# A change to a kernel

A Trainium2 kernel in raw Bass. Each change is traced through the code before it is run; then its result is given, and at the end why.

## The inputs

From the reference program:

~~~python
kernel_name = 'mk_conv_preact_d4_conv_nchw256_r4_29c0bb'
~~~

The reference program's inputs, by name, type and shape:

~~~text
x: float32 [16, 64, 16, 16]
L0_conv_od1_ca: float32 [16, 64]
L0_conv_od1_fs: float32 [64, 16]
L0_conv_od1_fc: float32 [64, 16]
L0_conv_od1_ff: float32 [64, 16]
L0_conv_od1_fw: float32 [64, 16]
L0_conv_od1_sp: float32 [1, 64, 3, 3]
L0_conv_od1_W: float32 [64, 64]
L0_conv_bn1_g: float32 [64]
L0_conv_bn1_b: float32 [64]
L0_conv_bn1_m: float32 [64]
L0_conv_bn1_v: float32 [64]
L0_conv_od2_ca: float32 [16, 64]
L0_conv_od2_fs: float32 [64, 16]
L0_conv_od2_fc: float32 [64, 16]
L0_conv_od2_ff: float32 [128, 16]
L0_conv_od2_fw: float32 [128, 16]
L0_conv_od2_sp: float32 [1, 64, 3, 3]
L0_conv_od2_W: float32 [128, 64]
L0_conv_bn2_g: float32 [128]
L0_conv_bn2_b: float32 [128]
L0_conv_bn2_m: float32 [128]
L0_conv_bn2_v: float32 [128]
L0_conv_proj_w: float32 [64, 128]
L0_conv_bn3_g: float32 [64]
L0_conv_bn3_b: float32 [64]
L0_conv_bn3_m: float32 [64]
L0_conv_bn3_v: float32 [64]
L0_conv_ca_w1: float32 [4, 64]
L0_conv_ca_w2: float32 [64, 4]
L0_conv_sa_w: float32 [1, 2, 7, 7]
L1_conv_Wk: float32 [64, 64]
L1_conv_bk: float32 [64]
L1_conv_Wq: float32 [64, 64]
L1_conv_bq: float32 [64]
L1_conv_Wv: float32 [64, 64]
L1_conv_bv: float32 [64]
L1_conv_Wr: float32 [64, 64]
L1_conv_br: float32 [64]
L1_conv_w_dw: float32 [64, 2]
L2_conv_W3: float32 [64, 64, 3, 3]
L2_conv_W1: float32 [64, 64]
L2_conv_b: float32 [64, 8]
L3_conv_w_qk: float32 [128, 64]
L3_conv_qk_g: float32 [128]
L3_conv_qk_b: float32 [128]
L3_conv_qk_m: float32 [128]
L3_conv_qk_v: float32 [128]
L3_conv_w_v: float32 [64, 64]
L3_conv_v_g: float32 [64]
L3_conv_v_b: float32 [64]
L3_conv_v_m: float32 [64]
L3_conv_v_v: float32 [64]
L3_conv_w_pe: float32 [64, 1, 5, 5]
L3_conv_pe_g: float32 [64]
L3_conv_pe_b: float32 [64]
L3_conv_pe_m: float32 [64]
L3_conv_pe_v: float32 [64]
L3_conv_w_proj: float32 [64, 64]
L3_conv_pr_g: float32 [64]
L3_conv_pr_b: float32 [64]
L3_conv_pr_m: float32 [64]
L3_conv_pr_v: float32 [64]
~~~

## The kernel

This version passes the check below. Parts that the changes do not touch are left out, as marked.

~~~python
from contextlib import ExitStack
import numpy as np
import concourse.bass as bass
from concourse import mybir
P = 128
C = 64
NB = 16
NP = NB // 2
W = 16
HW = W * W
CH = NP // 2
NG = NP // 2
GB = 2 * NG
NK = HW // P
HEADS = 8
HD = C // HEADS
AREA = 4
AP_ = HW // AREA
NT = NP * AREA
# ... lines 20 to 36 left out
    at, out = 0, {}
# ... lines 38 to 40 left out
    return out, at
PE_ROWS = 4
# ... lines 43 to 49 stand in the diff
    return jj if s == 0 else 2 + 2 * jj + s - 1
CHAIN = ([("norm", 0)] + [(n, 0) for n in ("ctx", "gate", "taps", "conv", "spread")] + [("y1",)]
         + [(n, 1) for n in ("ctx", "gate", "taps", "conv", "spread")]
         + [("y2", 0), ("y3", 0), ("y2", 1), ("y3", 1), ("mlp1",), ("mlp2",), ("h4T", 0), ("h4T", 1), ("conv7",),
            ("add", 0), ("add", 1)]
         + [("norm", 1), ("in1", 0), ("in1", 1), ("pyramid",), ("levels", 0), ("levels", 1), ("levels_T", 0),
            ("levels_T", 1), ("scores1", 0), ("scores1", 1), ("mix", 0), ("mix", 1), ("out1", 0), ("out1", 1)]
         + [("norm", 2), ("het", 0), ("het", 1)])
LAG = 3
def pos_step(j):
    return 3 if j + 1 < CH else 2
SCHEDULE = []
# ... lines 62 to 68 left out
TAIL = [("y2", 0, 1), ("mlp1", 0), ("mlp2", 0), ("y2", 1, 1), ("h4T", 0, 0), ("y3", 0, 1), ("h4T", 1, 0), ("y3", 1, 1), ("conv7", 0),
        ("mlp1", 1), ("mlp2", 1), ("add", 0, 0), ("add", 1, 0), ("h4T", 0, 1), ("h4T", 1, 1), ("norm", 1, 0), ("in1", 0, 0),
        ("conv7", 1), ("in1", 1, 0), ("add", 0, 1), ("add", 1, 1), ("pyramid", 0), ("norm", 1, 1)]
first, beyond = SCHEDULE.index(TAIL[0]), SCHEDULE.index(("levels", 0, 0))
assert sorted(SCHEDULE[first:beyond]) == sorted(TAIL)
SCHEDULE[first:beyond] = TAIL
del SCHEDULE[SCHEDULE.index(("norm", 2, 0)):]
# ... lines 76 to 82 stand in the diff
    def __getitem__(self, at):
        t = at[self.axis]
        g = (t.start if isinstance(t, slice) else t) // NG
        local = slice(t.start - NG * g, t.stop - NG * g) if isinstance(t, slice) else t - NG * g
        return self.groups[g][at[:self.axis] + (local,) + at[self.axis + 1:]]
def program(nc, x_in, const_in, weight_in, param_in, out):
# ... lines 89 to 97 left out
    with ExitStack() as ctx:
# ... lines 99 to 102 left out
        psum = ctx.enter_context(nc.psum_tensor("psum", [P, 8 * 512], F32))
        def bank(n, a=0, b=512):
            return psum[:, n * 512 + a:n * 512 + b]
        X = sb("X", NP * HW).rearrange("p (t n) -> p t n", t=NP)
# ... lines 107 to 121 left out
        v_pad = sb("v_pad", NP * 400).rearrange("p (t y x) -> p t y x", t=NP, y=20)
# ... lines 123 to 145 left out
        pe_w, pe4_w = sm(25), sm(10)
        km_s, km_t = sm(HG), sm(HG)
# ... lines 148 to 151 left out
        AREA_COLS = 33300
        region = sb("region", AREA_COLS)
        used = [0]
        def take(cols):
            used[0] += cols
            assert used[0] <= AREA_COLS, used[0]
            return region[:, used[0] - cols:used[0]]
# ... lines 159 to 166 left out
        used[0] = 0
# ... lines 168 to 180 left out
        used[0] = 0
# ... lines 182 to 188 left out
        q1 = xn1
        e_l = [pairs(), pairs(), ek]
# ... lines 191 to 212 stand in the diff
        stored = [sem(f"stored{r}") for r in range(4)]
        v4_ready = [sem(f"v4_ready{r}") for r in range(2)]
        names = ("half_ready pad_ready bn_ve_ready bn_pow_ready bias_ready bn_ready row_ready zero_ready zero3_ready diag_ready pe4_ready "
                 "xmean_ready y1_mm h1_ready y2_mm h2_ready y3_mm h3_ready max_ready mean_ready mlp1_mm mlp1_ready "
                 "mlp2_mm cag_tanh cag_ready h4_ready h4T_mm sT_part sT_ready conv7_mm map3_ready map3_mm  "
                 "k_mm  kbias_ready ek_ready ekT_mm ekT_ready xT_mm xT_ready vT_mm vT_ready qT_mm ql_ready "
# ... lines 219 to 225 stand in the diff
        (half_ready, pad_ready, bn_ve_ready, bn_pow_ready, bias_ready, bn_ready, row_ready, zero_ready, zero3_ready, diag_ready, pe4_ready,
         xmean_ready, y1_mm, h1_ready, y2_mm, h2_ready, y3_mm, h3_ready, max_ready, mean_ready, mlp1_mm, mlp1_ready,
         mlp2_mm, cag_tanh, cag_ready, h4_ready, h4T_mm, sT_part, sT_ready, conv7_mm, map3_ready, map3_mm,
         k_mm, kbias_ready, ek_ready, ekT_mm, ekT_ready, xT_mm, xT_ready, vT_mm, vT_ready, qT_mm, ql_ready,
# ... lines 230 to 236 stand in the diff
            [sem(f"{n}{i + 1}") for i in range(2)] for n in (
                "ctx_mm", "ctx_ready", "gate_mm", "gate_tanh", "gate_ready", "dyn_ready", "taps_mm", "taps_ready", "map_mm", "map_ready",
# ... lines 239 to 244 left out
        ring = {"bulk": [0, 1, 2, 3, 4, 5], "small": [6, 7]}
        claimed = {"bulk": 0, "small": 0}
        reader = {}
        where = {}
        def claim(pe, key, sem_of_reader, value, kind="bulk"):
            n = ring[kind][claimed[kind] % len(ring[kind])]
            claimed[kind] += 1
            if n in reader:
                pe.wait_ge(*reader[n])
            reader[n] = (sem_of_reader, value)
            where[key] = n
            return n
        block = ctx.enter_context(nc.Block())
        @block.tensor
        def _(pe):
            mm, tr = nc.tensor.matmul, nc.tensor.transpose
            def group_means(l, g, kind="small"):
                if l == 2 and g == 0:
                    kind = "bulk"
                pe.wait_ge(gn_mv[g], NG * (l + 1))
                if l == 0:
                    pe.wait_ge(pairavg_loaded, 16)
                n = claim(pe, ("gn", l, g), gn_coef[g], l + 1, kind)
                mm(bank(n, 0, 8), cst("pairavg"), mv[l][:, 4 * g:4 * g + 4, :].rearrange("p t s -> p (t s)"),
                   start=True, stop=True).then_inc(gn_avg[g], 1)
# ... lines 270 to 288 left out
            def tap_sums(i, g):
                src = conv_in[i][0]
# ... lines 291 to 452 left out
            def context_out(t):
# ... lines 454 to 456 left out
                for b in range(2):
                    half = slice(C * b, C * b + C)
# ... lines 459 to 469 left out
            def out_product(t):
# ... lines 471 to 473 left out
                for b in range(2):
                    half = slice(C * b, C * b + C)
                    last = mm(bank(n, 0, HW)[half, :], mix2[half, t, 0:C], q1[half, t, :], start=True, stop=True,
                              tile_position=(C * b, C * b))
                last.then_inc(y1out_mm, 1)
# ... lines 479 to 505 left out
            def het(jj, g, first, beyond):
                j = 2 * g + jj
                pe.wait_ge(xn_ready[g], 2 * NG + 2 * jj + 2)
                for tap in range(first, beyond):
                    dy, dx = divmod(tap, 3)
                    for b, p in QUADRANTS:
                        rows = slice(C * b, C * b + C)
                        last = mm(bank(where[("het", j, b)], 0, HW)[C * p:C * p + C, :], hetW[rows, tap, :],
                                  xn_pad[rows, 2 * j + p, dy:dy + W, dx:dx + W], start=False, stop=(tap == 8),
# ... lines 515 to 522 stand in the diff
                mm(bank(n), wt("qW"), xn3[:, 2 * j:2 * j + 2, :].rearrange("p t n -> p (t n)"), start=True, stop=True)\
                    .then_inc(q3_mm, 1)
            def keys_values3(j, kind):
                pe.wait_ge(xn_ready[j // 2], 3 * NG + 2 * (j % 2) + 2)
                at_k = claim(pe, ("k3", j), *((k3_ready, j) if j else (km_ready, HG)), "M")
                at_v = claim(pe, ("v3", j), v3_ready, j + 1, kind)
                src = xn3[:, 2 * j:2 * j + 2, :].rearrange("p t n -> p (t n)")
                for b in range(2):
                    own, other = (slice(C * s, C * s + C) for s in (b, 1 - b))
                    mm(bank(at_v)[other, :], wt("vW")[own, own], src[own, :], start=True, stop=True,
                       tile_position=(C * b, C * (1 - b)))
                    last = mm(bank(at_k)[own, :], wt("kW")[own, own], src[own, :], start=True, stop=True,
                              tile_position=(C * b, C * b))
                last.then_inc(kv3_mm, 1)
            def block3_v(t, kind):
                pe.wait_ge(v3_ready, t // 2 + 1)
                pe.wait_ge(twice_ready, 2 * (t + 1))
                n = claim(pe, ("va", t), va_ready, 2 * t + 2, kind)
                for a in range(AREA):
                    last = tr(bank(n, a * 128, (a + 1) * 128), v_twice[:, (4 * t + a) % 8, :, :].rearrange("p r m -> p (r m)"),
                              ident)
                last.then_inc(va_mm, 1)
# ... lines 545 to 551 stand in the diff
                              v4[:, j % 2, c, :, :, dx:dx + W], start=(dx == 0), stop=(dx == 4),
                              tile_position=(0, 32 * c))
                if dx == 4:
                    last.then_inc(pe_mm, 1)
            def scores3(t):
                j = t // 2
                if t % 2 == 0:
                    pe.wait_ge(q3_ready, j + 1)
                    pe.wait_ge(km_ready, HG * (j + 1))
# ... lines 561 to 571 left out
            def probs_T(w):
                pe.wait_ge(e3_ready, w + 1)
                n = claim(pe, ("e3T", w), e3T_ready, w + 1, "S" if w in (NT - 3, NT - 1) else "T")
                for q in range(4):
                    last = tr(bank(n, q * 128, (q + 1) * 128), e3[:, w % NE, q * 128:(q + 1) * 128], ident)
                last.then_inc(e3T_mm, 1)
            def values3(w):
                pe.wait_ge(e3T_ready, w + 1)
                t, r = divmod(w, 4)
# ... lines 581 to 587 stand in the diff
                        h = 4 * hh + 2 * hp
                        at = (2 * a2 + hp) * 128
                        for c in range(2):
# ... lines 591 to 611 stand in the diff
                     "mlp2": channel_mlp2, "h4T": tokens4, "conv7": conv7, "add": add0, "in1": in1, "pyramid": pyramid,
                     "levels": levels1, "levels_T": levels_T, "scores1": scores1, "mix": mix1, "out1": out1, "het_x": het_x,
                     "het": het, "start3": start3}
            for name, *at in SCHEDULE:
# ... lines 616 to 649 stand in the diff
            small_n = [0]
            stats_at = {}
# ... lines 652 to 669 left out
            def gn_variance(l, g):
                dve.wait_ge(gn_avg[g], l + 1)
                dve.wait_ge(gn_mv[g], NG * (l + 1))
                n = where[("gn", l, g)]
                avg = bank(n, 0, 8).rearrange("p (t s) -> p t s", t=4)
                c = slice(4 * g, 4 * g + 4)
                step(v.tensor_tensor(gn_d[l][:, c], mv[l][:, c, 0], avg[:, :, 0], ALU.subtract))
                step(v.tensor_tensor(gn_d2[l][:, c], gn_d[l][:, c], gn_d[l][:, c], ALU.mult))
                v.scalar_tensor_tensor(out=gn_ve[l][:, c], in0=gn_d2[l][:, c], scalar=GN_EPS, in1=avg[:, :, 1],
                                       op0=ALU.add, op1=ALU.add).then_inc(gn_var[g], 1)
            def gn_coefs(l, g):
                dve.wait_ge(gn_pow[g], l + 1)
                n = where[("gn", l, g)]
                avg = bank(n, 0, 8).rearrange("p (t s) -> p t s", t=4)
                c = slice(4 * g, 4 * g + 4)
                v.scalar_tensor_tensor(out=gn_nb[l][:, c], in0=avg[:, :, 0], scalar=-1.0, in1=gn_rs[l][:, c],
                                       op0=ALU.mult, op1=ALU.mult).then_inc(gn_coef[g], 1)
            def gn_apply(l, t, dst):
                dve.wait_ge(gn_coef[t // NG], l + 1)
                src = X[:, t, :]
                if len(dst.shape) == 3:
                    src = src.rearrange("p (y x) -> p y x", y=W)
                v.tensor_scalar(dst, src, gn_rs[l][:, t:t + 1], gn_nb[l][:, t:t + 1], ALU.mult, ALU.add)\
                    .then_inc(xn_ready[t // NG], 1)
            dve.wait_ge(param_loaded, 16)
            v.tensor_scalar(bn_ve, par("v"), 1e-5, None, ALU.add).then_inc(bn_ve_ready, 1)
# ... lines 696 to 700 left out
            def norm(l, g):
                if l == 0:
                    for t in range(NG * g, NG * (g + 1)):
                        gn_stats(0, t, x_loaded[t // 2], 16)
                    gn_aggr(0, g)
                    gn_variance(0, g)
                    gn_coefs(0, g)
                    c = slice(NG * g, NG * (g + 1))
                    v.tensor_tensor(xmean[:, c], gn_d[0][:, c], gn_rs[0][:, c], ALU.mult).then_inc(xmean_ready, 1)
                    for t in range(NG * g, NG * (g + 1)):
                        gn_apply(0, t, xn0[:, t, W:W + HW])
                elif l == 1 and g == 0:
                    map_sums(0, 1)
                    gn_variance(1, 0)
                    map_sums(1, 1)
                    mean4(1)
                    gn_coefs(1, 0)
                    for t in range(NG):
                        gn_apply(1, t, xn1[:, t, :])
                elif l == 1:
                    later_norm(1, g, lambda t: xn1[:, t, :])
                elif l == 2:
                    gn_variance(2, g)
                else:
                    dve.wait_ge(y1out_mm, NP)
                    later_norm(3, g, lambda t: xn3[:, t, :])
# ... lines 727 to 880 left out
            def mixing(j):
# ... lines 882 to 900 left out
                for t in ts:
                    dve.wait_ge(cw_mm, t + 1)
                    dve.wait_ge(dve_small, at[t])
                    v.scalar_tensor_tensor(out=mix2[:, t, 0:C], in0=bank(where[("cw", t)], 0, C),
                                           scalar=krec[:, t:t + 1], in1=mix[:, t, 0:C],
                                           op0=ALU.mult, op1=ALU.add).then_inc(mix_ready, 1)
            def add_out1(t):
                dve.wait_ge(y1out_mm, t + 1)
                v.scalar_tensor_tensor(out=X[:, t, :], in0=bank(where[("y1out", t)], 0, HW), scalar=w0br,
                                       in1=X[:, t, :], op0=ALU.add, op1=ALU.add).then_inc(x_ready[1], 1)
# ... lines 911 to 933 left out
            def stats3(jj, g):
                j = 2 * g + jj
                for t in (2 * j, 2 * j + 1):
                    gn_stats(3, t, x_ready[2], t + 1)
                gn_aggr(3, g, jj)
# ... lines 939 to 973 stand in the diff
                v.tensor_reduce(smax[:, w, :], src, X_AXIS, ALU.max).then_inc(smax_ready, 1)
            def softmax_in(w):
                src = bank(where[("s", w)]).rearrange("p (h m) -> p h m", h=HEADS)
                dve.wait_ge(smax_ready, w + 1)
                if w >= NE:
                    dve.wait_ge(e3_ready, w - NE + 1)
                v.tensor_tensor(s_sub[:, w % NE, :].rearrange("p (h m) -> p h m", h=HEADS), src,
                                smax[:, w, :].unsqueeze(2).broadcast_to([P, HEADS, AP_]), ALU.subtract)\
                    .then_inc(ssub_ready, 1)
            def normalise(t):
                dve.wait_ge(o_mm, 4 * (t + 1))
                if t >= 2:
                    dve.wait_ge(oT_mm, t - 1)
                src = bank(where[("o", t)], 0, AREA * 72).rearrange("p (g h e) -> p g h e", g=4, h=HEADS)
                v.reciprocal(orec[:, t, :, :], src[:, :, :, 8]).then_inc(orec_ready, 1)
                dve.wait_ge(orec_ready, t + 1)
                v.tensor_tensor(ob[:, t % 2, :, :].rearrange("p a (b h d) -> p (a b) h d", b=2, h=HEADS), src[:, :, :, 0:8],
                                orec[:, t, :, :].unsqueeze(3).broadcast_to([P, 4, HEADS, HD]), ALU.mult)\
# ... lines 992 to 998 stand in the diff
                                       in1=acc[:, t % 4, :], op0=ALU.add, op1=ALU.add).then_inc(opp_ready, 1)
            def add_out3(t):
                dve.wait_ge(y3out_mm, t + 1)
                dve.wait_ge(xt_ready, t + 1)
                if t >= 4:
                    dve.wait_ge(stored[t % 4], 32 * (t // 4))
                v.scalar_tensor_tensor(out=yout[:, t % 4, :], in0=bank(where[("y3out", t)], 0, HW),
                                       scalar=bn_s[:, BNPR:BNPR + 1], in1=X[:, t, :], op0=ALU.mult, op1=ALU.add)\
                    .then_inc(yout_ready, 1)
            steps = {"norm": norm, "ctx": context, "gate": gates, "spread": map_input,
                     "later_weights": later_weights, "y3": pool_max, "mlp1": channel_mlp1, "mlp2": channel_gate, "h4T": tokens4,
                     "conv7": conv7, "add": add0, "in1": in1, "levels": levels1, "scores1": scores1, "mix": mix1,
                     "out1": out1, "apply": apply2, "stats3": stats3, "start3": first_keys}
# ... lines 1012 to 1044 stand in the diff
            def gates(i, g):
                act.wait_ge(gate_mm[i], g + 1)
                n_gates = (4, 6)[i]
                a.activation((gate1, gate2)[i][:, :, NG * g:NG * (g + 1)],
                             bank(where[("gate", i, g)], 0, n_gates * NG).rearrange("p (k t) -> p k t", k=n_gates),
                             ACT.Tanh, scale=0.5).then_inc(gate_tanh[i], 1)
            def taps_out(i, g):
                act.wait_ge(taps_mm[i], g + 1)
                a.activation(taps_x[i][g][:, :, 1:1 + W], bank(where[("taps", i, g)], 0, HW).rearrange("p (y x) -> p y x", y=W),
                             ACT.Copy).then_inc(taps_ready[i], 1)
            def input_gate(i, g):
                for t in range(NG * g, NG * (g + 1)):
                    act.wait_ge(map_mm[i], t + 1)
                    a.activation(sp_map[i][:, t, :], bank(where[("map", i, t)], 0, HW), ACT.Tanh,
                                 scale=0.5).then_inc(map_ready[i], 1)
            def silu1(g):
                act.wait_ge(dyn_ready[0], 3 * (g + 1))
                for t in range(NG * g, NG * (g + 1)):
                    act.wait_ge(y1_mm, t // 2 + 1)
                    q = t % 2
                    a.activation(h1[:, t, W:W + HW], bank(where[("y1", t // 2)], q * HW, (q + 1) * HW), ACT.Silu,
                                 scale=sa1[:, 0, t:t + 1], bias=bn_t[:, BN1:BN1 + 1], accum_out=hsum1[:, t:t + 1])\
                        .then_inc(h1_ready, 1)
            def silu2(jj, g):
                act.wait_ge(dyn_ready[1], 3 * (g + 1))
                for t in (4 * g + 2 * jj, 4 * g + 2 * jj + 1):
                    for b in range(2):
                        act.wait_ge(y2_mm, 2 * t + b + 1)
                        a.activation(h2[:, t, b, :], bank(where[("y2", t, b)], 0, HW), ACT.Silu,
                                     scale=sa2[:, b, t:t + 1], bias=bn_t[:, BN2:BN2 + 1]).then_inc(h2_ready, 1)
            def silu3(jj, g):
                for t in (4 * g + 2 * jj, 4 * g + 2 * jj + 1):
                    act.wait_ge(y3_mm, t + 1)
                    a.activation(h3[:, t, :], bank(where[("y3", t)], 0, HW), ACT.Silu, scale=bn_s[:, BN3:BN3 + 1],
                                 bias=bn_t[:, BN3:BN3 + 1], accum_out=hsum3[:, t:t + 1]).then_inc(h3_ready, 1)
            def het_out(jj, g):
                j = 2 * g + jj
                act.wait_ge(bias_ready, 2)
                act.wait_ge(het_mm, j + 1)
                for b in range(2):
                    a.activation(X[:, 2 * j + b, :], bank(where[("het", j, b)], 0, HW), ACT.Identity, bias=hb_sum)\
                        .then_inc(x_ready[2], 1)
# ... lines 1087 to 1099 left out
            def exp_keys(j):
                act.wait_ge(kbias_ready, j + 1)
                for q in range(2):
                    t = 2 * j + q
                    a.activation(ek[:, t, :], bank(where[("k", j)], q * HW, (q + 1) * HW), ACT.Exp,
                                 bias=kbias[:, t:t + 1], accum_out=ksum[:, t:t + 1]).then_inc(ek_ready, 1)
# ... lines 1106 to 1110 left out
            def exp_level(j, s):
# ... lines 1112 to 1114 left out
                for q in range(2):
# ... lines 1116 to 1118 left out
                    else:
                        src = bank(where[("l", j * 2 + s - 1)], q * HW, (q + 1) * HW)
                    a.activation(e_l[s][:, t, :], src, ACT.Exp, bias=lbias[s][:, t:t + 1],
                                 accum_out=lsum[:, t, s:s + 1]).then_inc(el_ready[j // 2], 1)
            def pyramid_out(g):
                for s in (1, 2):
                    for jn in range(NK):
                        step = (g * 2 + s - 1) * NK + jn
                        act.wait_ge(lT_mm, step + 1)
                        a.activation(lT[s][:, jn, 4 * g:4 * g + 4, :], bank(where[("lT", step)]).rearrange("p (t c) -> p t c", t=4),
                                     ACT.Copy).then_inc(lT_ready, 1)
# ... lines 1130 to 1137 left out
            def channel_softmax(t):
                act.wait_ge(arec_ready, t + 1)
                for s in range(3):
                    last = a.activation(att[:, t, s, :], bank(where[("a", t)], s * C, (s + 1) * C), ACT.Exp, scale=lrec[:, t, s:s + 1],
                                        bias=abias[:, t, s:s + 1], accum_out=asum[:, t, s:s + 1])
# ... lines 1143 to 1166 left out
            def block3_q(j):
                act.wait_ge(q3_mm, j + 1)
                if j >= 2:
                    act.wait_ge(s_mm, 8 * (j - 1))
                a.activation(q3[:, j % 2, :, :].rearrange("p t m -> p (t m)"), bank(where[("q3", j)]), ACT.Identity,
                             scale=bn_s[:, BNQ:BNQ + 1], bias=bn_t[:, BNQ:BNQ + 1]).then_inc(q3_ready, 1)
            def block3_k(j):
                act.wait_ge(kv3_mm, j + 1)
                a.activation(k3[:, j % 2, :, :].rearrange("p t m -> p (t m)"), bank(where[("k3", j)]), ACT.Identity,
                             scale=bn_s[:, BNK:BNK + 1], bias=bn_t[:, BNK:BNK + 1]).then_inc(k3_ready, 1)
            def block3_v(j):
                act.wait_ge(kv3_mm, j + 1)
# ... lines 1179 to 1184 stand in the diff
                    act.wait_ge(s_mm, 8 * (j - 1))
                a.activation(km[:, j % 2, :, h, :], k3[:, j % 2, :, :],
                             ACT.Copy, scale=cst("headmask")[:, h:h + 1]).then_inc(km_ready, 1)
            def exp3(u):
# ... lines 1189 to 1191 left out
                a.activation(e3[:, u % NE, :], s_sub[:, u % NE, :], ACT.Exp, scale=HD ** -0.5).then_inc(e3_ready, 1)
            def probs_out(u):
                act.wait_ge(e3T_mm, u + 1)
                if u >= NE:
                    act.wait_ge(o_mm, u - NE + 1)
                a.activation(e3T[:, u % NE, :], bank(where[("e3T", u)]), ACT.Copy).then_inc(e3T_ready, 1)
# ... lines 1198 to 1215 stand in the diff
                        block3_k(j + 1)
                    if r8 == 4:
# ... lines 1218 to 1223 stand in the diff
            g_.memset(half_neg, -0.5).then_inc(half_ready, 1)
            def zero_pads(i):
                for g in range(2):
                    ts = slice(NG * g, NG * (g + 1))
                    rows = (xn0, h1)[i][:, ts, :].rearrange("p t (y x) -> p t y x", x=W)
                    g_.memset(rows[:, :, 0:W + 2:W + 1, :], 0.0).then_inc(pad_ready, 1)
                    g_.memset(wsps[i][:, ts, :, 6:32], 0.0).then_inc(pad_ready, 1)
                    g_.memset(taps_x[i][g][:, :, 0:W + 2:W + 1], 0.0).then_inc(pad_ready, 1)
            def zero_borders():
                g_.memset(xn_pad[:, :, 0:18:17, :], 0.0).then_inc(zero_ready, 1)
                g_.memset(xn_pad[:, :, 1:17, 0:18:17], 0.0).then_inc(zero_ready, 1)
                for a in (0, 18):
                    g_.memset(v_pad[:, :, a:a + 2, :], 0.0).then_inc(zero3_ready, 1)
                    g_.memset(v_pad[:, :, 2:18, a:a + 2], 0.0).then_inc(zero3_ready, 1)
            def gn_power(l, g):
                pool.wait_ge(gn_var[g], l + 1)
                c = slice(4 * g, 4 * g + 4)
                g_.tensor_tensor(gn_rs[l][:, c], gn_ve[l][:, c], half_neg[:, 0:4], ALU.pow).then_inc(gn_pow[g], 1)
# ... lines 1242 to 1245 left out
            g_.tensor_tensor(bn_ve, bn_ve, half_neg, ALU.pow).then_inc(bn_pow_ready, 1)
# ... lines 1247 to 1250 left out
            g_.tensor_scalar(pe_w, par("pe"), bn_s[:, BNPE:BNPE + 1], None, ALU.mult).then_inc(diag_ready, 1)
            pool.wait_ge(diag_ready, 1)
            pool.wait_ge(const_loaded, 16)
            for h in range(2):
                c = slice(5 * h, 5 * h + 5)
                g_.tensor_scalar(pe4_w[:, c], par("pe4")[:, c], bn_s[:, PE_HALF + h:PE_HALF + h + 1], None, ALU.mult)\
                    .then_inc(pe4_ready, 1)
# ... lines 1258 to 1276 stand in the diff
            def values_twice(j):
                pool.wait_ge(v3_ready, j + 1)
                if j:
                    pool.wait_ge(va_mm, 2 * j)
                for t in (2 * j, 2 * j + 1):
                    at = 4 * (t % 2)
                    for r in range(2):
# ... lines 1284 to 1296 stand in the diff
                sp.dma_start(X[:, 2 * j:2 * j + 2, :], x_dram[:, 2 * j:2 * j + 2, :]).then_inc(x_loaded[j], 16)
            load_x(0)
# ... lines 1299 to 1308 left out
            def shifted_values(j):
                sp.wait_ge(v3_ready, j + 1)
                if j >= 2:
                    sp.wait_ge(pe_mm, j - 1)
                for c in range(4):
                    for s in range(PE_ROWS):
                        sp.dma_start(v4[32 * s:32 * s + 32, j % 2, c, :, :, :],
                                     v_pad[32 * c:32 * c + 32, 2 * j:2 * j + 2, s:s + W, :]).then_inc(v4_ready[j % 2], 16)
            sp.wait_ge(x_ready[1], NP)
# ... lines 1318 to 1320 left out
            for t in range(NP):
                if t % 2 == 0 and t // 2 + 3 < CH:
                    shifted_values(t // 2 + 3)
                sp.wait_ge(yout_ready, t + 1)
                for q in range(2):
                    sp.dma_start(out_dram[t // 2, t % 2, q], yout[C * q:C * q + C, t % 4, :]).then_inc(stored[t % 4], 16)
            for r in range(4):
                sp.wait_ge(stored[r], 32 * NP // 4)
# ... lines 1329 to 1335 left out
    at, n = places(table)
# ... lines 1337 to 1342 left out
def constants():
# ... lines 1344 to 1346 left out
    def blur(ksize, sigma):
# ... lines 1348 to 1352 left out
        dy, dx = y[:, None] - y[None] + r, x[:, None] - x[None] + r
# ... lines 1354 to 1365 left out
        for dx in range(3):
# ... lines 1367 to 1397 left out
    beyond = (ky < 0) | (ky > 6) | (kx < 0) | (kx > 6)
# ... lines 1399 to 1403 left out
    het = i["L2_conv_W3"][order][:, order].reshape(C, C, 9).transpose(1, 2, 0)
    centre = np.where(np.arange(9)[:, None] == 4, i["L2_conv_W1"][order][:, order].T[:, None, :], 0.0)
    het = np.where(same, het, centre).reshape(C, 9 * C)
# ... lines 1407 to 1446 left out
~~~

## The check

Each version is built for the chip and then run in the instruction-level simulator with its race detector on. The run must end, and the outputs must be finite and agree with the reference within bounds. A version can fail by a data race, a semaphore race, a deadlock, NaN or inf, wrong values, a read of memory that it has not written, or a refusal by the build. The simulator fills memory that was never written with NaN and refuses most reads of bytes that still belong to an earlier tile.

## Change 1, to the kernel above

~~~diff
--- before.py
+++ after.py
@@ -43,7 +43,6 @@
 PADS = 6
 HG = 4
 QUADRANTS = [(b, p) for b in range(2) for p in range(2)]
-STEPS_MORE = 13
 DVE_TAPS = [(dy, dx) for dy in range(PE_ROWS, 5) for dx in range(5)]
 ND = len(DVE_TAPS)
 def level_step(jj, s):
@@ -76,7 +75,7 @@
 SCHEDULE += [("norm", 2, 0), ("mix", 1, 1), ("out1", 0, 1), ("het_x", 0, 0), ("apply", 0), ("het_x", 1, 0), ("out1", 1, 1),
              ("het", 0, 0, 0, 3), ("norm", 2, 1), ("apply", 1), ("het", 0, 0, 3, 9), ("het", 1, 0, 0, 9), ("stats3", 0, 0),
              ("het_x", 0, 1), ("stats3", 1, 0), ("het", 0, 1, 0, 6), ("norm", 3, 0), ("het", 0, 1, 6, 9), ("het_x", 1, 1),
-             ("stats3", 0, 1), ("het", 1, 1, 0, 3), ("start3",), ("het", 1, 1, 3, 9), ("stats3", 1, 1)]
+             ("stats3", 0, 1), ("het", 1, 1, 0, 3), ("start3",), ("het", 1, 1, 3, 6)]
 class ByGroup:
     def __init__(self, groups, axis):
         self.groups, self.axis = groups, axis
@@ -191,22 +190,32 @@
         e_lT = [tokens_of_pairs() for _ in range(3)]
         att = pairs(3 * C, "p (t s c) -> p t s c", s=3)
         ctxT = pairs(C)
+        l1_end = used[0]
         mix, mix2 = e_l[0], e_l[1]
         wr_s = sb("wr_s", 128)
         used[0] = 0
         xn3 = take(NP * HW).rearrange("p (t n) -> p t n", t=NP)
         q3, k3 = (take(2 * 512).rearrange("p (s t m) -> p s t m", s=2, t=8) for _ in range(2))
         km = take(2 * 4 * 512).rearrange("p (s t h m) -> p s t h m", s=2, t=8, h=HG)
-        va = take(NT * 144).rearrange("p (t b h e) -> p t b h e", t=NT, b=2, h=HEADS, e=9)
         NE = 4
         s_sub = take(NE * 512).rearrange("p (r n) -> p r n", r=NE)
         e3 = take(NE * 512).rearrange("p (r n) -> p r n", r=NE)
         e3T = take(NE * 512).rearrange("p (r n) -> p r n", r=NE)
+        VA_COLS = NT // 2 * 144
+        va_at = (used[0], used[0] + AREA_COLS // 2)
+        assert used[0] >= l1_end and va_at[0] + VA_COLS <= AREA_COLS // 2
+        va_half = [region[:, at:at + VA_COLS].rearrange("p (t b h e) -> p t b h e", t=NT // 2, b=2, h=HEADS, e=9) for at in va_at]
+        def values_of(t):
+            return va_half[t // NG][:, 4 * (t % NG):4 * (t % NG) + 4, :, :, :]
+        used[0] = AREA_COLS // 2
         ob = take(2 * 256).rearrange("p (s a c) -> p s a c", s=2, a=2)
         acc, opp, yout = (xn_pad.rearrange("p t y x -> p (t y x)")[:, a * HW:b * HW].rearrange("p (s n) -> p s n", n=HW)
                           for a, b in ((0, 4), (4, 6), (6, 10)))
         v4 = take(2 * 4 * 2 * 320).rearrange("p (s c t y x) -> p s c t y x", s=2, c=4, t=2, y=16)
         v_twice = take(8 * 2 * AP_).rearrange("p (t r m) -> p t r m", t=8, r=2)
+        low = take(NP * HW).rearrange("p (t n) -> p t n", t=NP)
+        low_part = take(4 * HW).rearrange("p (s t n) -> p s t n", s=2, t=2)
+        assert used[0] <= va_at[1]
         x_loaded = [sem(f"x_loaded{j}") for j in range(CH)]
         pairavg_loaded, const_loaded, param_loaded, w_early, w_late = (
             sem(n) for n in ("pairavg_loaded", "const_loaded", "param_loaded", "w_early", "w_late"))
@@ -219,7 +228,7 @@
                  " qsub_ready qexp_ready   qsm_ready q_mm q_ready "
                  "lT_mm lT_ready l_mm  a_mm ctxT_ready "
                  "amax_ready arec_ready att_ready cw_mm mix_ready y1out_mm  "
-                 "het_mm q3_mm q3_ready kv3_mm k3_ready km_ready kms_ready v3_ready twice_ready va_mm va_ready pe_mm acc_start acc_step "
+                 "het_mm q3_mm q3_ready kv3_mm k3_ready km_ready kms_ready v3_ready twice_ready va_mm va_ready pe_mm acc_ready low_product low_ready "
                  "s_mm smax_ready ssub_ready e3_ready e3T_mm e3T_ready o_mm orec_ready ob_ready oT_mm opp_ready "
                  "y3out_mm xt_ready yout_ready dve_small").split()
         S = {n: sem(n) for n in names}
@@ -230,7 +239,7 @@
          qsub_ready, qexp_ready, qsm_ready, q_mm, q_ready,
          lT_mm, lT_ready, l_mm, a_mm, ctxT_ready,
          amax_ready, arec_ready, att_ready, cw_mm, mix_ready, y1out_mm,
-         het_mm, q3_mm, q3_ready, kv3_mm, k3_ready, km_ready, kms_ready, v3_ready, twice_ready, va_mm, va_ready, pe_mm, acc_start, acc_step,
+         het_mm, q3_mm, q3_ready, kv3_mm, k3_ready, km_ready, kms_ready, v3_ready, twice_ready, va_mm, va_ready, pe_mm, acc_ready, low_product, low_ready,
          s_mm, smax_ready, ssub_ready, e3_ready, e3T_mm, e3T_ready, o_mm, orec_ready, ob_ready, oT_mm, opp_ready,
          y3out_mm, xt_ready, yout_ready, dve_small) = (S[n] for n in names)
         (ctx_mm, ctx_ready, gate_mm, gate_tanh, gate_ready, dyn_ready, taps_mm, taps_ready, map_mm, map_ready, xs_ready) = (
@@ -515,8 +524,8 @@
                                   tile_position=(C * b, C * p))
                 if beyond == 9:
                     last.then_inc(het_mm, 1)
-            ring.update(S=[0, 1, 2, 3], T=[4], M=[5], pos=[6], o=[7])
-            claimed.update(S=0, T=0, M=0, pos=0, o=0)
+            ring.update(S=[0, 3, 4, 7], T=[1], M=[5], pos=[6], o=[2], v0=[7])
+            claimed.update(S=0, T=0, M=0, pos=0, o=0, v0=0)
             def queries3(j, kind="M"):
                 pe.wait_ge(xn_ready[j // 2], 3 * NG + 2 * (j % 2) + 2)
                 n = claim(pe, ("q3", j), q3_ready, j + 1, kind)
@@ -545,7 +554,7 @@
             def block3_pos(j, dx):
                 if dx == 0:
                     pe.wait_ge(v4_ready[j % 2], 16 * 16 * (j // 2 + 1))
-                    claim(pe, ("pe", j), acc_start, 2 * j + 2, "pos")
+                    claim(pe, ("pe", j), acc_ready, j + 1, "pos")
                 n = where[("pe", j)]
                 for c in range(4):
                     last = mm(bank(n)[32 * c:32 * c + 32, :], w4[:, c % 2, dx, :],
@@ -581,7 +590,7 @@
                 b, hh = divmod(r, 2)
                 if r == 0:
                     pe.wait_ge(va_ready, 2 * t + 2)
-                    claim(pe, ("o", t), ob_ready, t + 1, "o")
+                    claim(pe, ("o", t), ob_ready, t + 1, "S" if t == NP - 1 else "o")
                 dst = bank(where[("o", t)])[:, 0:AREA * 72].rearrange("p (a b h e) -> p a b h e", a=2, b=2, h=HEADS)
                 for a2 in range(2):
                     for hp in range(2):
@@ -591,21 +600,21 @@
                             half = slice(64 * c, 64 * c + 64)
                             last = mm(dst[half, a2, 1 - b, h:h + 2, :].rearrange("p h e -> p (h e)"),
                                       e3T[:, w % NE, at + 64 * c:at + 64 * c + 64],
-                                      va[:, 4 * t + 2 * a2 + c, 1 - b, h:h + 2, :].rearrange("p h e -> p (h e)"),
+                                      values_of(t)[:, 2 * a2 + c, 1 - b, h:h + 2, :].rearrange("p h e -> p (h e)"),
                                       start=True, stop=True)
                 last.then_inc(o_mm, 1)
-            def back3(t):
+            def back3(t, kind="M"):
                 pe.wait_ge(ob_ready, t + 1)
-                n = claim(pe, ("oT", t), opp_ready, t + 1, "M")
+                n = claim(pe, ("oT", t), opp_ready, t + 1, kind)
                 for a2 in range(2):
                     last = tr(bank(n, a2 * 128, a2 * 128 + 128), ob[:, t % 2, a2, :], ident)
                 last.then_inc(oT_mm, 1)
-            def out3(t):
+            def out3(t, kind="M"):
                 pe.wait_ge(opp_ready, t + 1)
-                n = claim(pe, ("y3out", t), yout_ready, t + 1, "M" if t < NP - 2 else "S")
+                n = claim(pe, ("y3out", t), yout_ready, t + 1, kind)
                 mm(bank(n, 0, HW), wt("pW"), opp[:, t % 2, :], start=True, stop=True).then_inc(y3out_mm, 1)
             def start3():
-                keys_values3(0, "o")
+                keys_values3(0, "v0")
                 queries3(0, "pos")
             steps = {"norm": group_means, "ctx": context, "gate": gates, "taps": tap_sums, "conv": shift_taps,
                      "y1": y1, "y2": y2, "y3": y3, "mlp1": channel_mlp1,
@@ -616,34 +625,46 @@
                 if name in steps:
                     steps[name](*at)
             scores3(0)
+            het(1, 1, 6, 9)
+            block3_v(0, "M")
             pe.wait_ge(diag_ready, 3)
-            for w in range(NT + STEPS_MORE):
+            for w in range(NT):
                 t, r = divmod(w, 4)
                 j, r8 = divmod(w, 8)
-                if r == 0 and 1 <= t < NP:
+                if r == 0 and t >= 1:
                     scores3(t)
-                if 2 <= w < NT + 2:
+                if w >= 2:
                     probs_T(w - 2)
-                if 4 <= w < NT + 4:
+                if w == 3:
+                    group_means(3, 1, "o")
+                if w >= 4:
                     values3(w - 4)
-                if r == 1 and 0 <= t - 3 < NP:
+                if r == 1 and t >= 3:
                     back3(t - 3)
-                if r == 3 and 0 <= t - 3 < NP:
+                if r == 3 and t >= 3:
                     out3(t - 3)
                 if j + 1 < CH and r8 == 2:
                     keys_values3(j + 1, "pos")
                 if j + 1 < CH and r8 == 4:
                     queries3(j + 1)
-                if w == 0:
-                    block3_v(0, "M")
                 if r8 == 6 and j + 1 < CH:
                     block3_v(2 * (j + 1), "M")
                 if w == 1 or (1 <= j < CH and r8 == 0):
                     block3_v(2 * j + 1, "M")
-                if j < CH and 0 <= r8 - pos_step(j) < 5:
+                if 0 <= r8 - pos_step(j) < 5:
                     block3_pos(j, r8 - pos_step(j))
-                if w == 1:
-                    group_means(3, 1, "o")
+            probs_T(NT - 2)
+            values3(NT - 4)
+            back3(5)
+            probs_T(NT - 1)
+            values3(NT - 3)
+            back3(6, "o")
+            values3(NT - 2)
+            out3(5)
+            values3(NT - 1)
+            out3(6, "pos")
+            back3(7, "T")
+            out3(7, "o")
         @block.vector
         def _(dve):
             v = nc.vector
@@ -939,35 +960,17 @@
             def first_keys():
                 dve.wait_ge(kms_ready, 2)
                 dve.wait_ge(kv3_mm, 1)
-                for h in range(HG):
+                for h in range(HG - 1):
                     v.tensor_scalar(km[:, 0, :, h, :], bank(where[("k3", 0)]).rearrange("p (t m) -> p t m", t=8),
                                     km_s[:, h:h + 1], km_t[:, h:h + 1], ALU.mult, ALU.add).then_inc(km_ready, 1)
-            def values_in(t):
-                dve.wait_ge(va_mm, t + 1)
-                if t == 0:
-                    dve.wait_ge(zero3_ready, 7)
-                src = bank(where[("va", t)]).rearrange("p (a g h d) -> p a g h d", a=AREA, g=8, h=2)
-                for hh in range(2):
-                    half = slice(64 * hh, 64 * hh + 64)
-                    dst = va[half, 4 * t:4 * t + 4, :, :, :].rearrange("p t b (g h) e -> p t (b g) h e", h=2)
-                    v.tensor_copy(dst[:, :, :, hh, 0:8], src[half, :, :, hh, :]).then_inc(va_ready, 1)
-            def tap(t, i):
-                dy, dx = DVE_TAPS[i]
-                win = v_pad[:, t, dy:dy + W, dx:dx + W]
-                a = acc[:, t % 4, :].rearrange("p (y x) -> p y x", y=W)
-                if i == 0:
-                    dve.wait_ge(pe_mm, t // 2 + 1)
-                    q = t % 2
-                    prev = bank(where[("pe", t // 2)], q * HW, (q + 1) * HW).rearrange("p (y x) -> p y x", y=W)
-                    done_sem = acc_start
-                else:
-                    if i == 1:
-                        dve.wait_ge(acc_start, t + 1)
-                    else:
-                        dve.wait_ge(acc_step, (ND - 1) * 2 * (t // 2) + 2 * (i - 2) + t % 2 + 1)
-                    prev, done_sem = a, acc_step
-                v.scalar_tensor_tensor(out=a, in0=win, scalar=pe_w[:, 5 * PE_ROWS + i:5 * PE_ROWS + i + 1], in1=prev,
-                                       op0=ALU.mult, op1=ALU.add).then_inc(done_sem, 1)
+            def positions(j):
+                dve.wait_ge(pe_mm, j + 1)
+                dve.wait_ge(low_ready, (ND - 1) * (j + 1))
+                if j >= 2:
+                    dve.wait_ge(opp_ready, 2 * j - 2)
+                s = 2 * (j % 2)
+                v.tensor_tensor(acc[:, s:s + 2, :].rearrange("p s n -> p (s n)"), bank(where[("pe", j)]),
+                                low[:, 2 * j:2 * j + 2, :].rearrange("p t n -> p (t n)"), ALU.add).then_inc(acc_ready, 1)
             def softmax_max(w):
                 dve.wait_ge(s_mm, w + 1)
                 src = bank(where[("s", w)]).rearrange("p (h m) -> p h m", h=HEADS)
@@ -992,7 +995,7 @@
                     .then_inc(ob_ready, 1)
             def add_pos(t):
                 dve.wait_ge(oT_mm, t + 1)
-                dve.wait_ge(acc_step, (ND - 1) * 2 * (t // 2 + 1) - 1 + t % 2)
+                dve.wait_ge(acc_ready, t // 2 + 1)
                 if t >= 2:
                     dve.wait_ge(y3out_mm, t - 1)
                 v.scalar_tensor_tensor(out=opp[:, t % 2, :], in0=bank(where[("oT", t)], 0, HW), scalar=bn_t[:, BNPE:BNPE + 1],
@@ -1012,33 +1015,36 @@
             for name, *at in SCHEDULE:
                 if name in steps:
                     steps[name](*at)
-            dve.wait_ge(diag_ready, 3)
-            for w in range(NT + STEPS_MORE):
+            for w in range(NT):
                 t, r = divmod(w, 4)
-                j, r8 = divmod(w, 8)
-                if r == 0 and 0 <= t - 2 < NP:
+                if r == 0 and t >= 2:
                     normalise(t - 2)
-                if r == 0 and 0 <= t - 4 < NP:
+                if r == 0 and t >= 4:
                     add_out3(t - 4)
-                if r == 2 and 0 <= t - 3 < NP:
+                if r == 2 and t >= 3:
                     add_pos(t - 3)
-                if 1 <= j < CH and r8 == 1:
-                    values_in(2 * j + 1)
-                if w < NT:
-                    softmax_max(w)
-                for jj in range(CH):
-                    i = w - 8 * jj - 6 - pos_step(jj)
-                    if 0 <= i < ND:
-                        tap(2 * jj, i)
-                        tap(2 * jj + 1, i)
-                if w < NT:
-                    softmax_in(w)
-                if w in (1, 2):
-                    values_in(w - 1)
-                if r8 == 7 and j + 1 < CH:
-                    values_in(2 * (j + 1))
+                softmax_max(w)
+                if w >= 9 and w % 8 == 1:
+                    positions(w // 8 - 1)
+                softmax_in(w)
+                if w == 1:
+                    stats3(1, 1)
                 if w == 2:
-                    norm(3, 1)
+                    gn_variance(3, 1)
+                if w == 3:
+                    gn_coefs(3, 1)
+                if w in (4, 5, 6, 7):
+                    gn_apply(3, w, xn3[:, w, :])
+            normalise(6)
+            add_out3(4)
+            add_pos(5)
+            positions(3)
+            add_out3(5)
+            add_pos(6)
+            normalise(7)
+            add_out3(6)
+            add_pos(7)
+            add_out3(7)
         @block.scalar
         def _(act):
             a = nc.scalar
@@ -1179,6 +1185,21 @@
                 a.activation(v_pad[:, 2 * j:2 * j + 2, 2:18, 2:18],
                              bank(where[("v3", j)]).rearrange("p (t y x) -> p t y x", t=2, y=W), ACT.Identity,
                              scale=bn_s[:, BNV:BNV + 1], bias=bn_t[:, BNV:BNV + 1]).then_inc(v3_ready, 1)
+            def first_key():
+                act.wait_ge(kms_ready, 2)
+                act.wait_ge(kv3_mm, 1)
+                h = HG - 1
+                a.activation(km[:, 0, :, h, :], bank(where[("k3", 0)]).rearrange("p (t m) -> p t m", t=8), ACT.Identity,
+                             scale=km_s[:, h:h + 1], bias=km_t[:, h:h + 1]).then_inc(km_ready, 1)
+            def values_in(t):
+                act.wait_ge(va_mm, t + 1)
+                if t == 0:
+                    act.wait_ge(zero3_ready, 10)
+                src = bank(where[("va", t)]).rearrange("p (a g h d) -> p a g h d", a=AREA, g=8, h=2)
+                for hh in range(2):
+                    half = slice(64 * hh, 64 * hh + 64)
+                    dst = values_of(t)[half].rearrange("p t b (g h) e -> p t (b g) h e", h=2)
+                    a.activation(dst[:, :, :, hh, 0:8], src[half, :, :, hh, :], ACT.Copy).then_inc(va_ready, 1)
             def masked_keys(j, h):
                 act.wait_ge(k3_ready, j)
                 if j >= 2:
@@ -1198,18 +1219,22 @@
             def start3():
                 block3_v(0)
                 block3_q(0)
+                first_key()
             steps = {"gate": gates, "taps": taps_out, "conv": input_gate, "y1": silu1, "y2": silu2, "y3": silu3,
                      "mlp2": channel_gate, "h4T": second_scaled, "conv7": spatial_gate, "in1": in1, "pyramid": pyramid_out,
                      "levels": levels1, "levels_T": levels_T, "scores1": scores1, "stats3": het_out, "start3": start3}
             for name, *at in SCHEDULE:
                 if name in steps:
                     steps[name](*at)
+            het_out(1, 1)
             for w in range(NT + 2):
                 j, r8 = divmod(w, 8)
                 if w >= 2:
                     probs_out(w - 2)
                 if w < NT:
                     exp3(w)
+                if w < 2:
+                    values_in(w)
                 if j + 1 < CH:
                     if r8 == 2:
                         block3_v(j + 1)
@@ -1218,6 +1243,10 @@
                         block3_q(j + 1)
                     for h in {3: (0,), 4: (1,), 5: (2,), 6: (3,)}.get(r8, ()):
                         masked_keys(j + 1, h)
+                    if r8 == 6:
+                        values_in(2 * (j + 1))
+                if 1 <= j < CH and r8 == 0:
+                    values_in(2 * j + 1)
         @block.gpsimd
         def _(pool):
             g_ = nc.gpsimd
@@ -1258,19 +1287,21 @@
                 pool.wait_ge(pe4_ready, h + 1)
                 g_.tensor_tensor(w4[:, h, :, :], cst("eye4").unsqueeze(1).broadcast_to([P, 5, 32]),
                                  pe4_w[:, c].unsqueeze(2).broadcast_to([P, 5, 32]), ALU.mult).then_inc(diag_ready, 1)
+            for g in range(2):
+                g_.memset(va_half[g].rearrange("p t b h e -> p (t b h e)"), 0.0).then_inc(zero3_ready, 1)
+            pool.wait_ge(zero3_ready, 6)
+            for hh in range(2):
+                half = slice(64 * hh, 64 * hh + 64)
+                for g in range(2):
+                    ones = va_half[g][half].rearrange("p t b (g h) e -> p (t b g) h e", h=2)
+                    g_.memset(ones[:, :, hh, 8], 1.0).then_inc(zero3_ready, 1)
+            pool.wait_ge(zero3_ready, 10)
             gn_power(1, 0)
             gn_power(1, 1)
             gn_power(2, 0)
             gn_power(2, 1)
-            pool.wait_ge(y1out_mm, NP)
-            g_.memset(va.rearrange("p t b h e -> p (t b h e)"), 0.0).then_inc(zero3_ready, 1)
             gn_power(3, 0)
-            for hh in range(2):
-                pool.wait_ge(zero3_ready, 5 + hh)
-                half = slice(64 * hh, 64 * hh + 64)
-                ones = va[half, :, :, :, :].rearrange("p t b (g h) e -> p (t b g) h e", h=2)
-                g_.memset(ones[:, :, hh, 8], 1.0).then_inc(zero3_ready, 1)
-            pool.wait_ge(zero3_ready, 7)
+            pool.wait_ge(diag_ready, 3)
             def shifted_input(t):
                 pool.wait_ge(xn_ready[t // NG], 3 * NG + t % NG + 1)
                 g_.tensor_scalar(X[:, t, :], X[:, t, :], bn_t[:, BNPR:BNPR + 1], None, ALU.add).then_inc(xt_ready, 1)
@@ -1284,13 +1315,29 @@
                         g_.tensor_copy(v_twice[:, at:at + 4, r, :].rearrange("p t (y x) -> p t y x", y=4),
                                        v_pad[:, t, 2:18, 2:18].rearrange("p (t y) x -> p t y x", t=4))\
                             .then_inc(twice_ready, 1)
+            def lower_taps(j, first, beyond):
+                pair = slice(2 * j, 2 * j + 2)
+                total = low[:, pair, :].rearrange("p t (y x) -> p t y x", y=W)
+                for i in range(first, beyond):
+                    dy, dx = DVE_TAPS[i]
+                    win = v_pad[:, pair, dy:dy + W, dx:dx + W]
+                    part = low_part[:, i % 2, :, :].rearrange("p t (y x) -> p t y x", y=W)
+                    w_i = pe_w[:, 5 * PE_ROWS + i:5 * PE_ROWS + i + 1]
+                    g_.tensor_scalar(total if i == 0 else part, win, w_i, None, ALU.mult).then_inc(low_product, 1)
+                    if i:
+                        pool.wait_ge(low_product, ND * j + i + 1)
+                        if i > 1:
+                            pool.wait_ge(low_ready, (ND - 1) * j + i - 1)
+                        g_.tensor_tensor(total, total, part, ALU.add).then_inc(low_ready, 1)
             values_twice(0)
+            lower_taps(0, 0, 2)
             gn_power(3, 1)
-            for t in range(NP):
-                shifted_input(t)
             for j in range(CH):
+                lower_taps(j, 2 if j == 0 else 0, ND)
                 if j + 1 < CH:
                     values_twice(j + 1)
+                shifted_input(2 * j)
+                shifted_input(2 * j + 1)
         @block.sync
         def _(sp):
             def load_x(j):
~~~

### Trace

1. Hunks, in order.
- STEPS_MORE goes; the last `het` slice shrinks to taps 3 to 5 and `("stats3", 1, 1)` leaves SCHEDULE.
- Region: `va` becomes `va_half`, one piece at the tail of each half; `low` and `low_part` are new.
- Semaphores: acc_start and acc_step give way to acc_ready, low_product and low_ready.
- Rings: S=[0,3,4,7], T=[1], M=[5], pos=[6], o=[2], v0=[7].
- PE: `block3_pos`, `values3`, `back3`, `out3`, `start3` and the main loop change; the tail is written out.
- DVE: `first_keys` does three heads; `values_in` and `tap` leave; `positions` is new; stats and norm 3 of group 1 move into the loop.
- ACT: `first_key`, `values_in` and `het_out(1, 1)` arrive.
- Pool: va is zeroed early; `lower_taps` is new; `shifted_input` is interleaved.

2. Region sums in columns, with NP=8 and NT=32. xn3 2048, q3 and k3 2048, km 4096, three rings of 2048: 14336. VA_COLS is 16·144 = 2304, ending at 16640 ≤ 16650. The second half: 16650 + 512 + 5120 + 1024 + 2048 + 1024 = 26378 ≤ va_at[1] = 30986, and 30986 + 2304 = 33290 ≤ 33300. The term `used[0] >= l1_end` needs l1_end ≤ 14336. The takes that set l1_end are largely left out, so that sum cannot be formed.

3. Does the early va memset hit a live buffer? The old `pool.wait_ge(y1out_mm, NP)` goes with it. The block-1 layout is kept below va by the l1_end assertion. The earlier layout (behind the first `used[0] = 0`) is left out, so its tail cannot be compared with columns 14336 to 16640 and 30986 to 33290. Splitting va over both half tails fits a layout by group, but no printed line proves it. Open.

4. Va contents: four border memsets, then two va memsets make zero3_ready 6, `pool.wait_ge(zero3_ready, 6)`, four ones memsets make 10. ACT waits 10 before its first `values_in`, and PE waits `va_ready` 2t+2, so zeros, ones and data all precede `values3`. `values_of(7)` is va_half[1][12:16], in range. The ACT copy reads PSUM and writes SBUF fp32, which is legal.

5. Can `scores3(0)` stall on a bank that the unfinished het pair 3 holds? It claims S banks 0, 3, 4, 7 before `het(1, 1, 6, 9)`. If het 3 held one of 0, 3 or 4, the claim would wait for x_ready[2], which needs het_mm 4, behind it on PE. The bulk ring is six consecutive banks, but the claim count is in lines left out. The new S skips 1 and 2, and T and o (1, 2) are first used at w=2 and w=3, after the last het taps. That matches het 3 on banks 1 and 2. Bank 7 waits for v3_ready 1, which ACT gives in `start3`, before `het_out(1, 1)`. No printed line contradicts the placement.

6. First trips. ACT: start3, then het_out(1,1) on het_mm 4, then exp3(0), then values_in(0) on va_mm 1. PE issued het 6..9 and block3_v(0) before its loop; the latter needs twice_ready 2 from Pool's `values_twice(0)`, which needs only v3_ready 1. DVE w=1 runs stats3(1,1). PE w=3: `group_means(3, 1, "o")` needs gn_mv[1] 16. DVE w=2 gn_variance then meets gn_avg[1]; Pool reaches gn_power(3,1) after two taps; DVE w=3 gn_coefs gives gn_coef[1] 4, which releases bank 2 to values3(0) at w=4. No cycle.

7. Group 1 of xn3: DVE w=4 to 7 apply t=4..7, and keys_values3(2) at PE w=10 wants xn_ready[1] 14. Pool's shifted_input(4) wants 13. Both are met.

8. Middle trips. M at w=6 is va(2): it waits for q3_ready 2 and twice_ready 6, and Pool gets to `values_twice(1)` on v3_ready 2 (ACT w=2) and va_mm 2. At w=10, v3(2) on bank 6 waits for acc_ready 1; DVE `positions(0)` at w=9 needs pe_mm 1 (PE w=7) and low_ready 4. At w=13 back3(0), at DVE w=14 add_pos(0) with acc_ready 1, at PE w=15 out3(0). pe(3) at w=26 waits for acc_ready 3 from DVE w=25. All precede their waiters.

9. Tail. PE w=31 ends with probs_T(29), values3(27), out3(4). DVE then: normalise(6) on o_mm 28, add_out3(4) on y3out_mm 5. That frees bank 5 for back3(5), which add_pos(5) awaits. positions(3) has pe_mm 4 and low_ready 16. probs_T(31) takes an S bank; back3(6) takes bank 2 after ob_ready 7. out3(5) follows opp_ready 6, add_out3(5) follows that, and add_pos(6) has oT_mm 7. normalise(7) waits o_mm 32; values3(31) waits e3T_ready 32, available. out3(6) takes bank 6 after acc_ready 4. back3(7) takes bank 1 after e3T_ready 31. out3(7) takes bank 2 after opp_ready 7. The tail finishes.

10. lower_taps reuse: slot i%2 is rewritten two taps later. For i=3, the wait before add 2 (`low_ready` ≥ 4j+1) has covered add 1. For i=4, add 3's wait covers add 2. Across pairs, i=2 rewrites slot 0 after add 4 of the last pair; an i=1 product queued behind that add has been waited for, and each Q7 core works through its own partitions in order. First add: low_product 5j+2 covers product 0. Pool touches SBUF only. Sums of five taps equal the old chain up to rounding.

11. km_ready: does mixing engines blur the wait for 4? Three DVE increments plus one ACT increment make exactly 4. ACT's next, masked_keys(1,0), follows exp3(3), which needs scores and so all four. No ambiguity.

12. Bank 5 at start3: DVE `first_keys` and ACT `first_key` both wait only kms_ready 2 and kv3_mm 1, and both read `where[("k3", 0)]`. Nothing separates them. The Trainium skill's PSUM page says two engines reading one bank and quadrant together do raise a collision on the chip. No byte is written there until va(0), which waits km_ready 4, so values are not changed by order. Whether the simulator's detector counts two reads is not stated. This stays a real hazard.

13. Weighing: waits and counts close by hand, with no deadlock or wrong count found. Three points remain: the unordered read pair on bank 5, the early va memset against the unseen earlier layout, and the l1_end assertion. The riskiest access that closes is PE's read of va, closed by `act.wait_ge(zero3_ready, 10)` with va_ready. A pass is the forecast, with a data race the likeliest failure.

Verdict before the run: it passes the check (chance of passing: 60 in 100).

### Result

The version failed with a data race.

~~~text
PsumBankConflict: PSUM bank conflict (core 0): Activation READ(psum) and the earlier DVE READ(psum) both use PSUM bank 5, partitions 0-31, and nothing orders them: the earlier instruction is DVE instruction #356 and engine Activation is only synchronized with DVE instructions through #347.
Prior Instruction I-2693 : DVE TensorScalarPtr out=[dt.float32@region_set+4224:[[33300, 128], [256, 8], [1, 64]]] in=[dt.float32@psum_set+2560:[[4096, 128], [1, 512]], dt.float32@small_set+903:[[1200, 128], [1, 1]], dt.float32@small_set+907:[[1200, 128], [1, 1]]] op0=AluOpType.mult reverse0=False op1=AluOpType.add reverse1=False apply_transpose=False is_tensor_scalar_addr=False is_scalar_tensor_tensor=False is_tensor_tensor_scan=False negate_second_output=False  update:S[km_ready]++1
Current Instruction I-3293 : ACT Activation wait:S[kv3_mm]>=1 out=[dt.float32@region_set+4288:[[33300, 128], [256, 8], [1, 64]]] in=[dt.float32@psum_set+2560:[[4096, 128], [1, 512]], dt.float32@small_set+908:[[1200, 128], [1, 1]], dt.float32@small_set+904:[[1200, 128], [1, 1]], 0] func=ActivationFunctionType.Identity  update:S[km_ready]++1
~~~

## Trying a fix

Step 12 found this: `first_keys` is DVE I-2693, `first_key` is ACT I-3293, and `where[("k3", 0)]` is bank 5. ACT needs an order after all three DVE reads; `km_ready` at `HG - 1` supplies it and keeps the heads split.

~~~diff
--- before.py
+++ after.py
@@ -1189,4 +1189,5 @@
                 act.wait_ge(kms_ready, 2)
                 act.wait_ge(kv3_mm, 1)
+                act.wait_ge(km_ready, HG - 1)
                 h = HG - 1
                 a.activation(km[:, 0, :, h, :], bank(where[("k3", 0)]).rearrange("p (t m) -> p t m", t=8), ACT.Identity,
~~~

The three DVE increments are the only ones that can bring `km_ready` to 3 before ACT's own fourth, so the wait orders both readers and PE still sees four. DVE needs nothing that ACT issues after `first_key` to finish `first_keys`, so no cycle arises. The main risk is a fault later in block 3 that the early stop hid, such as a buffer reused by `lower_taps` or a bank order in the tail. Chance of passing: 80 in 100.

The patched version passed the check.

The run confirms the patch for the simulator; the patched version was not run on a chip. It cures the fault: ACT now reads bank 5 only after all three DVE reads. The split of the heads stays, and only the overlap of ACT's head with DVE's three is given up. Of the risks that the forecast named, later block 3 buffers and tail banks, none failed the check. The try's claim that no cycle arises also rests on DVE steps ahead of `first_keys` that are partly left out; the run, which ended, bears it out.

## Why change 1 failed

The rule is on the Trainium skill's PSUM page: two engines on one bank and quadrant must be ordered, reads against reads included. A shared wait on the matmul orders each reader after the write, but not the readers against each other. Before the change DVE alone read all four heads of that bank, in its queue order.

On a chip the page reports `PSUM_COLLISION` with status 1004 and wrong data from colliding reads whenever the two overlap; this kernel was not run on one.

The trace in hindsight. Step 12 found the exact pair; step 13 kept it open and named a data race the likeliest failure, but still forecast a pass. Step 12's "values are not changed by order" reasons from writes alone and leaves out an overlap of the two reads: the PSUM page it cited says colliding readers mostly get wrong data and lists ScalarE-read with VectorE-read as colliding. Two identical waits with no edge between the engines were enough to forecast a data race.

Step 11 counted `km_ready` correctly, but as the code stood that count did not order the two engines' reads; the wait added in the patched version does. Step 1 is wrong on one small point: norm 3 of group 1 already ran in the DVE loop, as `norm(3, 1)` at `w == 2`, and the change splits it over steps 2 to 7; only `stats3(1, 1)` moved in. Steps 3 and 2 left the early va memset and `l1_end` open; the patched version leaves those lines as they are, and it passed in the simulator.

To carry over. When two engines use one PSUM bank and quadrant, look for a wait, or a chain of waits, that orders their accesses, even when both only read; a common wait on the producing matmul is not one.
